# A change to a kernel

A Trainium2 kernel in raw Bass. Each change is traced through the code before it is run; then its result is given, and at the end why.

## The inputs

The reference program's inputs, by name, type and shape:

~~~text
dense_ctx: float32 [512, 16]
ids: int32 [512, 48]
tbl_0: float32 [1000, 32]
tbl_1: float32 [12500, 32]
tbl_2: float32 [1000, 32]
tbl_3: float32 [125000, 32]
tbl_4: float32 [1000, 32]
tbl_5: float32 [125000, 32]
tbl_6: float32 [1000, 32]
tbl_7: float32 [12500, 32]
tbl_8: float32 [12500, 32]
tbl_9: float32 [1000, 32]
tbl_10: float32 [1000, 32]
tbl_11: float32 [1000, 32]
tbl_12: float32 [125000, 32]
tbl_13: float32 [125000, 32]
tbl_14: float32 [1000, 32]
tbl_15: float32 [1250, 32]
tbl_16: float32 [125000, 32]
tbl_17: float32 [12500, 32]
tbl_18: float32 [1250, 32]
tbl_19: float32 [125000, 32]
tbl_20: float32 [1000, 32]
tbl_21: float32 [1000, 32]
tbl_22: float32 [1250, 32]
tbl_23: float32 [125000, 32]
tbl_24: float32 [12500, 32]
tbl_25: float32 [1000, 32]
tbl_26: float32 [12500, 32]
tbl_27: float32 [12500, 32]
tbl_28: float32 [1000, 32]
tbl_29: float32 [1000, 32]
tbl_30: float32 [1000, 32]
tbl_31: float32 [1000, 32]
tbl_32: float32 [1250, 32]
tbl_33: float32 [1000, 32]
tbl_34: float32 [1000, 32]
tbl_35: float32 [1000, 32]
tbl_36: float32 [1250, 32]
tbl_37: float32 [1000, 32]
tbl_38: float32 [1250, 32]
tbl_39: float32 [1000, 32]
tbl_40: float32 [1250, 32]
tbl_41: float32 [1250, 32]
tbl_42: float32 [1000, 32]
tbl_43: float32 [1000, 32]
tbl_44: float32 [1000, 32]
tbl_45: float32 [1000, 32]
tbl_46: float32 [1000, 32]
tbl_47: float32 [1000, 32]
W_top1: float32 [448, 512]
b_top1: float32 [512]
W_top2: float32 [512, 256]
b_top2: float32 [256]
W_top3: float32 [256, 1]
L0_rec_W1: float32 [2304, 128]
L0_rec_b1: float32 [128]
L0_rec_W2: float32 [6144, 128]
L0_rec_b2: float32 [128]
L0_rec_W3: float32 [6144, 128]
L0_rec_b3: float32 [128]
~~~

## The kernel

This version passes the check below. Parts that the changes do not touch are left out, as marked.

~~~python
from contextlib import ExitStack
import numpy as np
import concourse.bass as bass
import concourse.mybir as mybir
ROWS = [1000, 12500, 1000, 125000, 1000, 125000, 1000, 12500, 12500, 1000, 1000, 1000, 125000, 125000,
        1000, 1250, 125000, 12500, 1250, 125000, 1000, 1000, 1250, 125000, 12500, 1000, 12500, 12500,
        1000, 1000, 1000, 1000, 1250, 1000, 1000, 1000, 1250, 1000, 1250, 1000, 1250, 1250, 1000, 1000,
        1000, 1000, 1000, 1000]
F = len(ROWS)
E = 32
B = 512
P = 128
NB = B // P
TILES = NB * E
CTX = 16
SHIFTS = F // 2 + 1
PAIRS = F * (F + 1) // 2
KT = -(-PAIRS // P)
REST = PAIRS - (KT - 1) * P
COPIES = (0, 32, 64)
STACK = COPIES[-1] + REST
assert REST <= 32
Z = KT * P
Q = 4
BANKS = F // Q
RING = 5
HID1, HID2 = 512, 256
TAKES = ("ADADADADADAD", "DADADADADADD")
A_BANKS = [[n for n in range(BANKS) if t[n] == "A"] for t in TAKES]
D_BANKS = [[n for n in range(BANKS) if t[n] == "D"] for t in TAKES]
NA = [len(a) for a in A_BANKS]
PRODS, FMAS = [Q * len(a) for a in A_BANKS], [Q * len(d) for d in D_BANKS]
CHAINS = 2
SUMS = [n + 1 for n in NA]
CHUNKS = (1, 2, 0, 3)
GATHERS, SPREAD, GROUP = 2, 8, 12
W1_SETUP = 7
SETUP = W1_SETUP + 2 * BANKS
PAIR_BANK = (1, 0, 0)
PAIRS_AT = (12, 14, 17)
LAST_USER = [max(m for m in range(BANKS) if (BANKS + m) % RING == r) for r in range(RING)]
SCALE = 4
HALF_RANGE = 2.0 ** -13
SQUARE = 2.0 ** -8
TINY = 1e-30
TINY0 = 1e-15
EXPONENT = 0x7F800000
def build(nc, ids, tables, ctx_in, select, pairs_of, w_pair, w_pair_t, w2, w3, b_cin, wt1, bt1, wt2, bt2, wt3, out):
    f32, f16, i32, u32 = mybir.dt.float32, mybir.dt.float16, mybir.dt.int32, mybir.dt.uint32
    ALU, ACT, AX = mybir.AluOpType, mybir.ActivationFunctionType, mybir.AxisListType
    with ExitStack() as stack:
        def sb(name, shape, dt=f32):
            return stack.enter_context(nc.sbuf_tensor(name, shape, dt))
        def ps(name, shape, dt=f32):
            return stack.enter_context(nc.psum_tensor(name, shape, dt))
        def sem(name):
            return stack.enter_context(nc.semaphore(name))
        def wait(eng, s, value):
            if not (isinstance(value, int) and value <= 0):
                eng.wait_ge(s, value)
# ... lines 61 to 65 left out
        prods = [work[:, 0:n0].rearrange("p (a o) -> p a o", a=NA[0]),
                 work[:, n0:n0 + n1].rearrange("p (a o) -> p a o", a=NA[1])]
        zT = work[:, n0 + n1:n0 + n1 + Z].rearrange("p (t c) -> p t c", c=P)
        w1s = sb("w1s", [P, KT, P])
        w1b = sb("w1b", [P, KT, P])
        wsq = sb("wsq", [P, KT, P])
        wst, zst = sb("wst", [P, P], f16), sb("zst", [P, P], f16)
        sel = sb("sel", [2 * F, Z], f16)
        member = sb("member", [P, KT, F])
        xs0 = sb("xs0", [P, 2, F])
        x0hl = sb("x0hl", [P, 2, P], f16)
        x0T = sb("x0T", [P, P], f16)
        mx0, sc0 = sb("mx0", [P, 2, 2]), sb("sc0", [P, 2])
# ... lines 79 to 95 left out
        part = [sb(f"part{l}", [P, Q * P]) for l in (2, 3)]
# ... lines 97 to 116 left out
        misc = [ps(f"m{n}", [P, Q * P]) for n in range(2)]
# ... lines 118 to 127 left out
        s_setup = sem("setup_done")
        s_scaled = sem("weights_scaled_in_psum")
        s_xx = sem("xx_tiles")
        s_x0 = sem("x0_scale_steps")
        s_xs0, s_x0hi, s_x0lo = sem("x0_scaled"), sem("x0_hi"), sem("x0_lo")
        s_msq = sem("layer1_unit")
        s_x0pad = sem("x0_padded")
        s_x0t = sem("x0T_ready")
        s_zt, s_zts = sem("pair_sums_in_psum"), sem("squares_saved")
        s_zst = sem("stacked_squares_ready")
        s_mpsq = sem("x0_unit_squared")
        s_l1 = sem("layer1_in_psum")
        s_m = [sem(f"merged{l}") for l in (2, 3)]
        s_pre = [sem(f"pre{l}") for l in (1, 2, 3)]
        s_relu = [sem(f"relu{l}") for l in (1, 2)]
        s_scale = [sem(f"scale{l}_steps") for l in (1, 2)]
# ... lines 144 to 147 left out
        s_prod = [sem(f"products{l}") for l in (2, 3)]
        s_fma = [sem(f"fmas{l}") for l in (2, 3)]
        s_sum = [sem(f"sums{l}") for l in (2, 3)]
        s_pool = [sem(f"pooled{l}") for l in (1, 2, 3)]
        s_xc = [sem(f"xc{l}_ready") for l in (2, 3)]
        s_tt, s_tts, s_low, s_h1p, s_h1, s_h2p, s_h2, s_yp, s_ys, s_out = (
            sem(n) for n in ("hT_in_psum", "hT_saved", "low_ready", "h1_in_psum", "h1_ready", "h2_in_psum",
                             "h2_ready", "y_in_psum", "y_saved", "y_stored"))
        def bank_done(eng, layer, tile, n):
            if n in A_BANKS[layer]:
                wait(eng, s_prod[layer], tile * PRODS[layer] + Q * (A_BANKS[layer].index(n) + 1))
            else:
                wait(eng, s_fma[layer], tile * FMAS[layer] + Q * (D_BANKS[layer].index(n) + 1))
        def steps(eng, step):
            for v in range(-4, 1):
                step(v, v % 2)
            with eng.Fori(0, (TILES - 6) // 2) as pair:
                step(pair * 2 + 1, 1)
                step(pair * 2 + 2, 0)
            for v in range(TILES - 5, TILES):
                step(v, v % 2)
        def active(tile):
            return not isinstance(tile, int) or 0 <= tile < TILES
        block = stack.enter_context(nc.Block())
        @block.sync
        def _(sp):
            sp.dma_start(ids_sb[:], ids.rearrange("(b p) f -> p b f", p=P)).then_inc(s_ids, 16)
            sp.dma_start(w1s[:], w_pair).then_inc(s_in, 16)
            sp.dma_start(w1b[:], w_pair_t).then_inc(s_in, 16)
            sp.dma_start(member[:], pairs_of).then_inc(s_in, 16)
            for l in range(3):
                sp.dma_start(brow[:, l * P:(l + 1) * P], b_cin[l].rearrange("(a n) -> a n", a=1)).then_inc(s_in, 16)
            for l, w in enumerate((w2, w3)):
                for c in range(4):
                    n = F * P // 4
                    sp.dma_start(raw[l][:, c * n:(c + 1) * n], w[:, c * n:(c + 1) * n]).then_inc(s_w[l][c], 16)
            sp.dma_start(sel[:], select).then_inc(s_sel, 16)
            sp.dma_start(low[:, :, F:F + CTX], ctx_in.rearrange("(b p) c -> p b c", p=P)).then_inc(s_top, 16)
            sp.dma_start(wt1_sb[0:F, 0, :], wt1[0:F, :]).then_inc(s_top, 16)
            sp.dma_start(wt1_sb[F:F + CTX, 0, :], wt1[F + 3 * P:F + 3 * P + CTX, :]).then_inc(s_top, 16)
            sp.dma_start(wt1_sb[:, 1:4, :], wt1[F:F + 3 * P, :].rearrange("(c p) n -> p c n", p=P)).then_inc(s_top, 16)
            sp.dma_start(wt2_sb[:], wt2.rearrange("(c p) n -> p c n", p=P)).then_inc(s_top, 16)
            with nc.allow_non_contiguous_dma(reason="a few hundred bias and weight scalars"):
                sp.dma_start(wt3_sb[:], wt3.rearrange("(c p) n -> p (c n)", p=P)).then_inc(s_top, 16)
                sp.dma_start(bt1_sb[:], bt1.rearrange("(c p) -> p c", p=P)).then_inc(s_top, 16)
                sp.dma_start(bt2_sb[:], bt2.rearrange("(c p) -> p c", p=P)).then_inc(s_top, 16)
            def transpose_x0(t, parity):
                wait(sp, s_x0lo, t + 1)
                wait(sp, s_zt, t * 3)
                sp.dma_start(x0T[:], x0hl[:, parity, :], transpose=True).then_inc(s_x0t, 16)
            def transpose_x(l, t, parity):
                wait(sp, s_lo[l], t + 1)
                wait(sp, s_y[l], (t - 1) * BANKS)
                sp.dma_start(xT[l][:, parity, 0, :], hi[l][:], transpose=True).then_inc(s_xt[l], 16)
                sp.dma_start(xT[l][:, parity, 1, :], lo[l][:], transpose=True).then_inc(s_xt[l], 16)
            def step(v, parity):
                t0, t1, t2 = v + 3, v + 2, v + 1
                if active(t0):
                    transpose_x0(t0, 1 - parity)
                if active(t1):
                    transpose_x(0, t1, parity)
                if active(t2):
                    transpose_x(1, t2, 1 - parity)
            for v in range(-4, TILES):
                step(v, v % 2)
            sp.wait_ge(s_ys, 1)
            sp.dma_start(out.rearrange("n a -> a n"), y_sb[:]).then_inc(s_out, 16)
            sp.wait_ge(s_out, 16)
        @block.gpsimd
        def _(pool):
            def gather(b, fields, landed=None):
                for f in fields:
                    pool.indirect_dma_start(
                        emb[:, b, f, :], None, tables[f],
                        bass.IndirectOffsetOnAxis(ap=ids_sb[:, b, f:f + 1], axis=0)).then_inc(landed or s_gather[b], 16)
            def spread(b, e0, n):
                t0 = b * E + e0
                src = emb[:, b, :, e0:e0 + n].rearrange("p f e -> p e f")
                pool.wait_ge(s_gather[b], 16 * F)
                pool.tensor_copy(xx[:, t0:t0 + n, :], src).then_inc(s_xx, n)
            pool.memset(x0hl[:], 0.0).then_inc(s_x0pad, 1)
            pool.memset(eye32[:], 0.0).then_inc(s_const, 1)
            pool.memset(eye16[:], 0.0).then_inc(s_const, 1)
            pool.memset(ones[:], 1.0).then_inc(s_const, 1)
            pool.wait_ge(s_const, 3)
            for m in (eye32, eye16):
                pool.affine_select(out=m[:], in_=m[:], compare_op=ALU.not_equal, fill=1.0, base=0,
                                   pattern=[[-1, P]], channel_multiplier=1).then_inc(s_const, 1)
            pool.wait_ge(s_ids, 16)
            for f, landed in zip(range(0, F, GROUP), s_first):
                gather(0, range(f, f + GROUP), landed)
            def sums(layer, tile):
                s, done = s_sum[layer], tile * SUMS[layer]
                p, a = prods[layer], part[layer]
                def written(m):
                    wait(pool, s_prod[layer], tile * PRODS[layer] + (m + 1) * Q)
                wait(pool, s, done)
                written(1)
                pool.tensor_tensor(a[:], p[:, 0, :], p[:, 1, :], ALU.add).then_inc(s, 1)
                for m in range(2, NA[layer]):
                    written(m)
                    wait(pool, s, done + m - 1)
                    pool.tensor_tensor(a[:], a[:], p[:, m, :], ALU.add).then_inc(s, 1)
                n = NA[layer] - 1
                wait(pool, s, done + n)
                pool.tensor_tensor(a[:, 0:2 * P], a[:, 0:2 * P], a[:, 2 * P:4 * P], ALU.add).then_inc(s, 1)
                wait(pool, s, done + n + 1)
                wait(pool, s_m[layer], tile)
                pool.tensor_tensor(psum[layer][:], a[:, 0:P], a[:, P:2 * P], ALU.add).then_inc(s, 1)
            def x0_scaled(t):
                wait(pool, s_x0, t * 2 + SCALE)
                wait(pool, s_x0lo, t)
                pool.tensor_tensor(xs0[:], xx[:, bass.ds(t, 2), :], sc0[:].unsqueeze(2).to_broadcast([P, 2, F]),
                                   ALU.mult).then_inc(s_xs0, 2)
            def x0_lo(t):
                wait(pool, s_x0hi, t + 2)
                pool.tensor_tensor(x0hl[:, :, F:2 * F], xs0[:], x0hl[:, :, 0:F], ALU.subtract).then_inc(s_x0lo, 2)
            def step(v, parity, b=None, fields=(), columns=None):
                if parity == 0 and active(v + 4):
                    x0_scaled(v + 4)
                gather(b, fields[0:1])
                if active(v + 1):
                    sums(0, v + 1)
                if parity == 0 and active(v + 4):
                    x0_lo(v + 4)
                gather(b, fields[1:2])
                if columns:
                    spread(b, *columns)
                if active(v):
                    sums(1, v)
            for v in range(-4, 1):
                step(v, v % 2)
            for b in range(NB):
                v = b * E + 1
                if b + 1 < NB:
                    for f in range(0, F, GATHERS):
                        step(v, v % 2, b + 1, fields=range(f, f + GATHERS))
                        v += 1
                    for e in range(0, E, SPREAD):
                        step(v, v % 2, b + 1, columns=(e, SPREAD))
                        v += 1
                    end = (b + 1) * E
                else:
                    end = TILES - 6
                with pool.Fori(0, (end + 1 - v) // 2) as pair:
                    step(pair * 2 + v, 1)
                    step(pair * 2 + v + 1, 0)
            for v in range(TILES - 5, TILES):
                step(v, v % 2)
        @block.tensor
        def _(pe):
            pe.wait_ge(s_const, 5)
            pe.wait_ge(s_in, 6 * 16)
            nc.tensor.matmul(misc[1][:, 0:3 * P], ones[:], brow[:], start=True, stop=True).then_inc(s_wpe, 1)
            pe.wait_ge(s_setup, 1)
            for k in range(KT):
                ins = nc.tensor.matmul(misc[0][0:F, 0:P], member[:, k, :], w1s[:, k, :], start=k == 0, stop=k == KT - 1)
            ins.then_inc(s_wpe, 1)
            pe.wait_ge(s_wchain, 10)
            for g in range(2):
                ins = nc.tensor.transpose(misc[0][0:1, g * P:(g + 1) * P], wmax[:, 8 + g:9 + g], eye32[:])
            ins.then_inc(s_wpe, 1)
            pe.wait_ge(s_wchain, 13)
            nc.tensor.matmul(misc[1][:, 0:2], ones[:], wmaxr[:, 4:6], start=True, stop=True).then_inc(s_wpe, 1)
            pe.wait_ge(s_sel, 16)
            pe.wait_ge(s_setup, SETUP)
            def pair_sums(t, g):
                if g == 0:
                    wait(pe, s_x0t, (t + 1) * 16)
                    wait(pe, s_zts, (t - 1) * 3 + 1)
                elif g == 1:
                    wait(pe, s_pool[0], t + 1)
                else:
                    wait(pe, s_zts, t * 3 + 2)
                for k in range(4 * g, min(4 * g + 4, KT)):
                    ins = nc.tensor.matmul(misc[PAIR_BANK[g]][:, (k % 4) * P:(k % 4 + 1) * P],
                                           sel[:, k * P:(k + 1) * P], x0T[0:2 * F, :], start=True, stop=True)
                ins.then_inc(s_zt, 1)
            def layer1(t, c):
                if c == 0:
                    wait(pe, s_zts, t * 3 + 3)
                    wait(pe, s_zst, t + 1)
                for k in (2 * c, 2 * c + 1):
                    z, w = (zT[:, k, :], wsq[:, k, :]) if k < KT - 1 else (zst[0:STACK, :], wst[0:STACK, :])
                    ins = nc.tensor.matmul(misc[0][:, 0:P], z, w, start=k == 0, stop=k == KT - 1)
                if 2 * c + 2 == KT:
                    ins.then_inc(s_l1, 1)
            def y_item(layer, t, m, parity):
                if m == 0:
                    wait(pe, s_xt[layer], (t + 1) * 32)
                dst = ybank[(layer * BANKS + m) % RING]
                cols = slice(m * Q * P, (m + 1) * Q * P)
                for i, (a, w) in enumerate(((0, whi), (0, wlo), (1, whi))):
                    ins = nc.tensor.matmul(dst[:], xT[layer][:, parity, a, :], w[layer][:, cols], start=i == 0, stop=i == 2)
                ins.then_inc(s_y[layer], 1)
            def bank_free(v, n):
                for back, first in ((0, n - RING), (1, 2 * BANKS - 1)):
                    for i in range(first, -1, -1):
                        layer, tile = i // BANKS, v + 1 - i // BANKS - back
                        if i % RING == n % RING and active(tile):
                            return bank_done(pe, layer, tile, i % BANKS)
            def step(v, parity):
                t0, t1, t2, t3 = v + 3, v + 2, v + 1, v
                for n in range(2 * BANKS):
                    if n in PAIRS_AT and active(t0):
                        pair_sums(t0, PAIRS_AT.index(n))
                    if 1 <= n < 6 and active(t1):
                        layer1(t1, n - 1)
                    layer, tile = (0, t2) if n < BANKS else (1, t3)
                    if active(tile):
                        bank_free(v, n)
                        y_item(layer, tile, n % BANKS, (1 - parity, parity)[layer])
            steps(pe, step)
            last = TILES - 1
            pe.wait_ge(s_top, 8 * 16)
            for l in (0, 1):
                pe.wait_ge(s_pool[l], TILES + 1)
                bank_done(pe, 1, last, LAST_USER[l])
                for b in range(NB):
                    ins = nc.tensor.transpose(ybank[l][:, b * P:(b + 1) * P], pooled[:, b, l, :], eye32[:])
                ins.then_inc(s_tt, 1)
            pe.wait_ge(s_low, NB)
            bank_done(pe, 1, last, LAST_USER[2])
            for b in range(NB):
                ins = nc.tensor.transpose(ybank[2][0:F + CTX, b * P:(b + 1) * P], low[:, b, :], eye32[:])
            ins.then_inc(s_tt, 1)
            wait(pe, s_zts, TILES * 3)
            h1bank = [misc[0], misc[1], ybank[3], ybank[4]]
            bank_done(pe, 1, last, LAST_USER[3])
            bank_done(pe, 1, last, LAST_USER[4])
            for i, c in enumerate(CHUNKS):
                if i == 2:
                    pe.wait_ge(s_pool[2], TILES + 1)
                    for b in range(NB):
                        ins = nc.tensor.transpose(ends[:, b * P:(b + 1) * P], pooled[:, b, 2, :], eye32[:])
                    ins.then_inc(s_tt, 1)
                pe.wait_ge(s_tts, i + 1)
                k = F + CTX if c == 0 else P
                for m in range(HID1 // P):
                    ins = nc.tensor.matmul(h1bank[m][:], wt1_sb[0:k, c, m * P:(m + 1) * P], hT[0:k, c, :],
                                           start=i == 0, stop=c == 3)
                    if c == 3:
                        ins.then_inc(s_h1p, 1)
            for c in range(HID1 // P):
                pe.wait_ge(s_h1, c + 1)
                for m in range(HID2 // P):
                    ins = nc.tensor.matmul(ybank[m][:], wt2_sb[:, c, m * P:(m + 1) * P], h1[:, c, :],
                                           start=c == 0, stop=c == HID1 // P - 1)
                    if c == HID1 // P - 1:
                        ins.then_inc(s_h2p, 1)
            for c in range(HID2 // P):
                pe.wait_ge(s_h2, c + 1)
                ins = nc.tensor.matmul(ybank[2][0:1, :], wt3_sb[:, c:c + 1], h2[:, c, :],
                                       start=c == 0, stop=c == HID2 // P - 1)
            ins.then_inc(s_yp, 1)
        @block.scalar
        def _(act):
            act.wait_ge(s_wchain, 16)
            for l in range(2):
                nc.scalar.activation(whi[l][:], raw[l], ACT.Copy, scale=winv[:, 0:1]).then_inc(s_split, 1)
                for n in range(BANKS):
                    i = l * BANKS + n
                    if i >= RING:
                        act.wait_ge(s_setup, W1_SETUP + i - RING + 1)
                    nc.scalar.activation(ybank[i % RING][:], raw[l][:, n * Q * P:(n + 1) * Q * P], ACT.Copy,
                                         scale=winv[:, 0:1]).then_inc(s_scaled, 1)
            act.wait_ge(s_setup, SETUP)
            act.wait_ge(s_x0pad, 1)
            def products(layer, t, m, parity):
                a = A_BANKS[layer].index(m)
                bank = ybank[(layer * BANKS + m) % RING]
                if a == 0:
                    wait(act, s_xc[layer], t + 1)
                wait(act, s_y[layer], t * BANKS + m + 1)
                wait(act, s_sum[layer], (t - 1) * SUMS[layer] + max(a, 1))
                for k in range(Q):
                    j = m * Q + k
                    nc.scalar.activation(prods[layer][:, a, k * P:(k + 1) * P], bank[:, k * P:(k + 1) * P],
                                         ACT.Copy, scale=xc[layer][:, parity, j:j + 1]).then_inc(s_prod[layer], 1)
            def x0_hi(t):
                wait(act, s_xs0, t + 2)
                wait(act, s_x0t, t * 16)
                nc.scalar.activation(x0hl[:, :, 0:F], xs0[:], ACT.Copy).then_inc(s_x0hi, 2)
            def x0_unit(t):
                wait(act, s_x0, t * 2 + 3)
                wait(act, s_pre[0], t)
                nc.scalar.activation(mpsq[:], mp0[:], ACT.Square).then_inc(s_mpsq, 2)
                wait(act, s_mpsq, t + 2)
                nc.scalar.activation(msq[:], mpsq[:], ACT.Copy, scale=zunit[:]).then_inc(s_msq, 2)
            def square_pairs(t, g):
                wait(act, s_zt, t * 3 + g + 1)
                if g == 0:
                    wait(act, s_l1, t)
                n = min(4, KT - 1 - 4 * g)
                if g == 2:
                    rest = misc[PAIR_BANK[g]][0:STACK, n * P:(n + 1) * P]
                    nc.scalar.activation(zst[0:STACK, :], rest, ACT.Square, scale=SQUARE)
                    nc.scalar.activation(misc[PAIR_BANK[g]][0:STACK, (n + 1) * P:(n + 2) * P], rest, ACT.Square,
                                         scale=SQUARE)
                nc.scalar.activation(zT[:, 4 * g:4 * g + n, :].rearrange("p t c -> p (t c)"),
                                     misc[PAIR_BANK[g]][:, 0:n * P], ACT.Square, scale=SQUARE).then_inc(s_zts, 1)
            def relu(l, t):
                wait(act, s_pre[l], t + 1)
                wait(act, s_scale[l], t * SCALE)
                nc.scalar.activation(outp[l], outp[l], ACT.Relu, accum_out=tot[l][:, 0:1]).then_inc(s_relu[l], 1)
            def hi_part(l, t):
                wait(act, s_scale[l], t * SCALE + 4)
                wait(act, s_fma[l], (t - 1) * FMAS[l])
                wait(act, s_xt[l], t * 32)
                nc.scalar.activation(hi[l][:], outp[l], ACT.Copy, scale=sc[l][:]).then_inc(s_hi[l], 1)
            def columns(l, t, parity):
                nc.scalar.activation(xc[l][:, parity, :], xx[:, bass.ds(t, 1), :].rearrange("p a f -> p (a f)"),
                                     ACT.Copy, scale=mpw[l][:]).then_inc(s_xc[l], 1)
            def step(v, parity):
                t0, t1, t2, t3 = v + 3, v + 2, v + 1, v
                other = 1 - parity
                for n in range(2 * BANKS):
                    if n in A_BANKS[0] and active(t2):
                        products(0, t2, n, other)
                    if n - BANKS in A_BANKS[1] and active(t3):
                        products(1, t3, n - BANKS, parity)
                    if n == 4 and active(t1):
                        relu(0, t1)
                    if n == 6 and parity == 1 and active(v + 3):
                        x0_unit(v + 3)
                    if n == 10 and parity == 0 and active(v + 4):
                        x0_hi(v + 4)
                    if n == 8 and active(t1):
                        hi_part(0, t1)
                        columns(0, t1, parity)
                    if n in PAIRS_AT and active(t0):
                        square_pairs(t0, PAIRS_AT.index(n))
                    if n == 17 and active(t2):
                        relu(1, t2)
                    if n == 21 and active(t2):
                        hi_part(1, t2)
                        columns(1, t2, other)
            steps(act, step)
            for i, c in enumerate(CHUNKS):
                k = F + CTX if c == 0 else P
                act.wait_ge(s_tt, i + 1)
                nc.scalar.activation(hT[0:k, c, :], (ybank[2], ybank[0], ybank[1], ends)[c][0:k, :], ACT.Copy).then_inc(s_tts, 1)
            act.wait_ge(s_top, 8 * 16)
            h1bank = [misc[0], misc[1], ybank[3], ybank[4]]
            for m in range(HID1 // P):
                act.wait_ge(s_h1p, m + 1)
                nc.scalar.activation(h1[:, m, :], h1bank[m][:], ACT.Relu, bias=bt1_sb[:, m:m + 1]).then_inc(s_h1, 1)
            for m in range(HID2 // P):
                act.wait_ge(s_h2p, m + 1)
                nc.scalar.activation(h2[:, m, :], ybank[m][:], ACT.Relu, bias=bt2_sb[:, m:m + 1]).then_inc(s_h2, 1)
            act.wait_ge(s_yp, 1)
            nc.scalar.activation(y_sb[:], ybank[2][0:1, :], ACT.Copy).then_inc(s_ys, 1)
        @block.vector
        def _(dve):
            for l in range(3):
                nc.vector.memset(pooled[:, :, l, :], 0.0).then_inc(s_pool[l], 1)
            def raw_max(l):
                for c in range(4):
                    dve.wait_ge(s_w[l][c], 16)
                    n = F * P // 4
                    nc.vector.tensor_reduce(wmax[:, 4 * l + c:4 * l + c + 1], raw[l][:, c * n:(c + 1) * n], axis=AX.X,
                                            op=ALU.max, apply_absolute_value=True).then_inc(s_wchain, 1)
            dve.wait_ge(s_in, 6 * 16)
            nc.vector.tensor_tensor(w1s[:], w1s[:], w1b[:], ALU.add).then_inc(s_setup, 1)
            dve.wait_ge(s_setup, 1)
            nc.vector.tensor_scalar(wsq[:], w1s[:], 0.5, None, ALU.mult).then_inc(s_setup, 1)
            dve.wait_ge(s_wpe, 1)
            nc.vector.tensor_copy(bcin[:].rearrange("p l o -> p (l o)"), misc[1][:, 0:3 * P]).then_inc(s_setup, 1)
            raw_max(0)
            dve.wait_ge(s_wpe, 2)
            dve.wait_ge(s_setup, 2)
            nc.vector.scalar_tensor_tensor(wsq[0:F, 0, :], misc[0][0:F, 0:P], -0.5, w1s[0:F, 0, :], ALU.mult,
                                           ALU.add).then_inc(s_setup, 1)
            dve.wait_ge(s_setup, 4)
            nc.vector.tensor_reduce(wmax[:, 9:10], wsq[:].rearrange("p t o -> p (t o)"), axis=AX.X, op=ALU.max,
                                    apply_absolute_value=True).then_inc(s_wchain, 1)
            raw_max(1)
            dve.wait_ge(s_wchain, 9)
            nc.vector.tensor_reduce(wmax[:, 8:9], wmax[:, 0:8], axis=AX.X, op=ALU.max).then_inc(s_wchain, 1)
            dve.wait_ge(s_wpe, 3)
            nc.vector.tensor_reduce(wmaxr[:, 0:2], misc[0][0:1, 0:2 * P].rearrange("p (g n) -> p g n", g=2), axis=AX.X,
                                    op=ALU.max).then_inc(s_wchain, 1)
            dve.wait_ge(s_wchain, 11)
            nc.vector.tensor_scalar(wmaxr[:, 2:4], wmaxr[:, 0:2], TINY, HALF_RANGE, ALU.max, ALU.mult).then_inc(s_wchain, 1)
            dve.wait_ge(s_wchain, 12)
            nc.vector.tensor_scalar(wmaxr[:, 4:6].bitcast(u32), wmaxr[:, 2:4].bitcast(u32), EXPONENT, None,
                                    ALU.bitwise_and).then_inc(s_wchain, 1)
            dve.wait_ge(s_wpe, 4)
            nc.vector.tensor_copy(wpow[:], misc[1][:, 0:2]).then_inc(s_wchain, 1)
            dve.wait_ge(s_wchain, 14)
            nc.vector.reciprocal(winv[:], wpow[:]).then_inc(s_wchain, 1)
            nc.vector.tensor_scalar(zunit[:], wpow[:, 1:2], SQUARE ** -2, None, ALU.mult).then_inc(s_wchain, 1)
            dve.wait_ge(s_wchain, 15)
            nc.vector.tensor_scalar(wsq[:], wsq[:], winv[:, 1:2], None, ALU.mult).then_inc(s_setup, 1)
            dve.wait_ge(s_setup, 5)
            nc.vector.tensor_copy(wst[:], wsq[:, KT - 1, :]).then_inc(s_setup, 1)
            dve.wait_ge(s_setup, 6)
            rows = slice(COPIES[2], COPIES[2] + REST)
            nc.vector.tensor_tensor(wst[rows, :], wsq[rows, KT - 1, :], wst[rows, :], ALU.subtract).then_inc(s_setup, 1)
            for i in range(2 * BANKS):
                l, n = i // BANKS, i % BANKS
                cols = slice(n * Q * P, (n + 1) * Q * P)
                dve.wait_ge(s_scaled, i + 1)
                nc.vector.tensor_tensor(wlo[l][:, cols], ybank[i % RING][:], whi[l][:, cols],
                                        ALU.subtract).then_inc(s_setup, 1)
            def spread(g, e0, e1):
                fields = slice(g * GROUP, (g + 1) * GROUP)
                return nc.vector.tensor_copy(xx[:, e0:e1, fields], emb[:, 0, fields, e0:e1].rearrange("p f e -> p e f"))
# ... lines 556 to 561 left out
            def x0_scale(t, i):
                s, done = s_x0, t * 2
                if i == 0:
                    wait(dve, s_xx, t + 2)
                    nc.vector.tensor_reduce(mx0[:, 0, :], xx[:, bass.ds(t, 2), :], axis=AX.X, op=ALU.max,
                                            apply_absolute_value=True).then_inc(s, 1)
                elif i == 1:
                    wait(dve, s, done + 1)
                    nc.vector.tensor_scalar(mx0[:, 1, :], mx0[:, 0, :], TINY0, HALF_RANGE, ALU.max, ALU.mult).then_inc(s, 1)
                elif i == 2:
                    wait(dve, s, done + 2)
                    wait(dve, s_msq, t)
                    nc.vector.tensor_scalar(mp0[:].bitcast(u32), mx0[:, 1, :].bitcast(u32), EXPONENT, None,
                                            ALU.bitwise_and).then_inc(s, 1)
                else:
                    wait(dve, s, done + 3)
                    wait(dve, s_xs0, t)
                    nc.vector.reciprocal(sc0[:], mp0[:]).then_inc(s, 1)
            def stacked_lo(t):
                rows = slice(COPIES[1], COPIES[1] + REST)
                wait(dve, s_zts, t * 3 + 3)
                nc.vector.tensor_tensor(zst[rows, :], misc[0][rows, 2 * P:3 * P], zst[rows, :],
                                        ALU.subtract).then_inc(s_zst, 1)
            def fma(layer, t, q, parity):
                m, k = D_BANKS[layer][q // Q], q % Q
                j, c = m * Q + k, k % CHAINS
                if q == 0:
                    wait(dve, s_xc[layer], t + 1)
                if k == 0:
                    wait(dve, s_y[layer], t * BANKS + m + 1)
                y = ybank[(layer * BANKS + m) % RING][:, k * P:(k + 1) * P]
                col = xc[layer][:, parity, j:j + 1]
                mine = acc[layer][:, c * P:(c + 1) * P]
                if q == 0:
                    ins = nc.vector.scalar_tensor_tensor(mine, y, col, bcin[:, layer + 1, :], ALU.mult, ALU.add)
                elif q < CHAINS:
                    ins = nc.vector.tensor_scalar(mine, y, col, None, ALU.mult)
                else:
                    wait(dve, s_fma[layer], t * FMAS[layer] + q - CHAINS + 1)
                    dst = chain_end[layer][c] if q >= FMAS[layer] - CHAINS else mine
                    ins = nc.vector.scalar_tensor_tensor(dst, y, col, mine, ALU.mult, ALU.add)
                ins.then_inc(s_fma[layer], 1)
            def merge(layer, t, i):
                if i == 0:
                    wait(dve, s_fma[layer], (t + 1) * FMAS[layer] - 1)
                    wait(dve, s_sum[layer], (t + 1) * SUMS[layer])
                    nc.vector.tensor_tensor(msum[layer][:], chain_end[layer][0], psum[layer][:],
                                            ALU.add).then_inc(s_m[layer], 1)
                else:
                    wait(dve, s_fma[layer], (t + 1) * FMAS[layer])
                    wait(dve, s_m[layer], t + 1)
                    nc.vector.tensor_tensor(outp[layer + 1], chain_end[layer][1], msum[layer][:],
                                            ALU.add).then_inc(s_pre[layer + 1], 1)
            def pre1(t, parity):
                wait(dve, s_l1, t + 1)
                wait(dve, s_msq, t + 1)
                nc.vector.scalar_tensor_tensor(outp[0], outp[0], msq[:, parity:parity + 1], bcin[:, 0, :], ALU.mult,
                                               ALU.add).then_inc(s_pre[0], 1)
            def scale(l, t, i):
                s, done = s_scale[l], t * SCALE
                if i == 0:
                    wait(dve, s_relu[l], t + 1)
                    nc.vector.tensor_scalar(tot[l][:, 1:2], tot[l][:, 0:1], TINY, HALF_RANGE, ALU.max,
                                            ALU.mult).then_inc(s, 1)
                elif i == 1:
                    wait(dve, s, done + 1)
                    nc.vector.tensor_scalar(mp[l][:].bitcast(u32), tot[l][:, 1:2].bitcast(u32), EXPONENT, None,
                                            ALU.bitwise_and).then_inc(s, 1)
                elif i == 2:
                    wait(dve, s, done + 2)
                    wait(dve, s_hi[l], t)
                    nc.vector.reciprocal(sc[l][:], mp[l][:]).then_inc(s, 1)
                else:
                    wait(dve, s_xc[l], t)
                    nc.vector.tensor_scalar(mpw[l][:], mp[l][:], wpow[:, 0:1], None, ALU.mult).then_inc(s, 1)
            def lo_part(l, t):
                wait(dve, s_hi[l], t + 1)
                wait(dve, s_xt[l], t * 32)
                nc.vector.scalar_tensor_tensor(lo[l][:], outp[l], sc[l][:], hi[l][:], ALU.mult,
                                               ALU.subtract).then_inc(s_lo[l], 1)
            def over_e(l, t):
                wait(dve, s_pre[l], t + 1)
                wait(dve, s_pool[l], t + 1)
                dst = pooled[:, bass.ds(t >> 5, 1), l, :].rearrange("p a o -> p (a o)")
                nc.vector.scalar_tensor_tensor(dst, outp[l], 0.0, dst, ALU.max, ALU.add).then_inc(s_pool[l], 1)
            def x0_over_e(b):
                nc.vector.tensor_reduce(low[:, b, 0:F], emb[:, b, :, :], axis=AX.X, op=ALU.add).then_inc(s_low, 1)
            def step(v, parity):
                t1, t2, t3 = v + 2, v + 1, v
                other = 1 - parity
                if isinstance(v, int) and v == TILES - 1:
                    x0_over_e(NB - 1)
                for n in range(2 * BANKS):
                    layer, m = n // BANKS, n % BANKS
                    if m not in D_BANKS[layer]:
                        continue
                    for k in range(Q):
                        if active((t2, t3)[layer]):
                            fma(layer, (t2, t3)[layer], D_BANKS[layer].index(m) * Q + k, (other, parity)[layer])
                        if n == 1 and parity == 0 and active(v + 4):
                            x0_scale(v + 4, k)
                        if n == 5 and active(t3 - 1):
                            if k == 0:
                                merge(1, t3 - 1, 0)
                            if k == 2:
                                merge(1, t3 - 1, 1)
                        if n == 3 and k == 3 and active(t1):
                            pre1(t1, parity)
                        if n == 7 and active(t1):
                            scale(0, t1, k)
                        if n == 9 and active(t1):
                            if k == 1:
                                lo_part(0, t1)
                            if k == 3:
                                over_e(0, t1)
                        if n == 11 and k == 0 and active(t3 - 1):
                            over_e(2, t3 - 1)
                        if n == 16 and active(t2):
                            if k == 1:
                                merge(0, t2, 0)
                            if k == 3:
                                merge(0, t2, 1)
                        if n == 20 and active(t2):
                            scale(1, t2, k)
                        if n == 22 and k == 0 and active(t1 + 1):
                            stacked_lo(t1 + 1)
                        if n == 22 and active(t2):
                            if k == 1:
                                lo_part(1, t2)
                            if k == 3:
                                over_e(1, t2)
                    if n == 14 and isinstance(v, int) and TILES - NB <= v < TILES - 1:
                        x0_over_e(v - TILES + NB)
            steps(dve, step)
            for i in range(2):
                merge(1, TILES - 1, i)
            over_e(2, TILES - 1)
def pair_rows():
    pairs = [(i, (i + d) % F) for d in range(SHIFTS) for i in range(F)][:PAIRS]
    first = np.array([i * F + j for i, j in pairs])
    second = np.array([j * F + i for i, j in pairs])
    return first, second
def kernel(**inputs):
# ... lines 705 to 708 left out
    def given(name, a):
        a = np.ascontiguousarray(a)
        arrays[name] = a
        return nc.dram_tensor(name, a.shape, mybir.dt.from_np(a.dtype), kind="ExternalInput").ap()
    first, second = pair_rows()
    w1 = np.asarray(inputs["L0_rec_W1"])
    def copied(a):
        for c in COPIES[1:]:
            a[Z - P + c:Z - P + c + REST] = a[Z - P:Z - P + REST]
        return a
    def by_tile(a):
        return a.reshape(KT, P, -1).transpose(1, 0, 2)
    def weights(rows, off_diagonal):
        w = np.zeros((Z, P), w1.dtype)
        w[off_diagonal:PAIRS] = w1[rows[off_diagonal:]]
        return by_tile(copied(w))
# ... lines 725 to 745 left out
    out = nc.dram_tensor("out", (B, 1), mybir.dt.float32, kind="ExternalOutput").ap()
# ... lines 747 to 750 left out
~~~

## The check

Each version is built for the chip and then run in the instruction-level simulator with its race detector on. The run must end, and the outputs must be finite and agree with the reference within bounds. A version can fail by a data race, a semaphore race, a deadlock, NaN or inf, wrong values, a read of memory that it has not written, or a refusal by the build. The simulator fills memory that was never written with NaN and refuses most reads of bytes that still belong to an earlier tile.

## Change 1, to the kernel above

~~~diff
--- before.py
+++ after.py
@@ -31,10 +31,13 @@
 NA = [len(a) for a in A_BANKS]
 PRODS, FMAS = [Q * len(a) for a in A_BANKS], [Q * len(d) for d in D_BANKS]
 CHAINS = 2
-SUMS = [n + 1 for n in NA]
+SUMS = [n - 1 for n in NA]
+ADDED = 2
 CHUNKS = (1, 2, 0, 3)
 GATHERS, SPREAD, GROUP = 2, 8, 12
-W1_SETUP = 7
+W1_SETUP = 8
+KF = KT - 1
+L1_PASSES = 3 * KF + 1
 SETUP = W1_SETUP + 2 * BANKS
 PAIR_BANK = (1, 0, 0)
 PAIRS_AT = (12, 14, 17)
@@ -69,7 +72,9 @@
         w1s = sb("w1s", [P, KT, P])
         w1b = sb("w1b", [P, KT, P])
         wsq = sb("wsq", [P, KT, P])
-        wst, zst = sb("wst", [P, P], f16), sb("zst", [P, P], f16)
+        w1h, w1l = sb("w1h", [P, KT, P], f16), sb("w1l", [P, KF, P], f16)
+        zh, zl = sb("zh", [P, KF, P], f16), sb("zl", [P, KF, P], f16)
+        wst, zst = w1h[:, KF, :], sb("zst", [P, P], f16)
         sel = sb("sel", [2 * F, Z], f16)
         member = sb("member", [P, KT, F])
         xs0 = sb("xs0", [P, 2, F])
@@ -134,7 +139,8 @@
         s_x0pad = sem("x0_padded")
         s_x0t = sem("x0T_ready")
         s_zt, s_zts = sem("pair_sums_in_psum"), sem("squares_saved")
-        s_zst = sem("stacked_squares_ready")
+        s_zst, s_zl = sem("stacked_squares_ready"), sem("squares_lo")
+        s_dma = [sem(f"products{l}_added") for l in (2, 3)]
         s_mpsq = sem("x0_unit_squared")
         s_l1 = sem("layer1_in_psum")
         s_m = [sem(f"merged{l}") for l in (2, 3)]
@@ -201,13 +207,13 @@
                 sp.dma_start(xT[l][:, parity, 0, :], hi[l][:], transpose=True).then_inc(s_xt[l], 16)
                 sp.dma_start(xT[l][:, parity, 1, :], lo[l][:], transpose=True).then_inc(s_xt[l], 16)
             def step(v, parity):
-                t0, t1, t2 = v + 3, v + 2, v + 1
+                t0, t1, t3 = v + 3, v + 2, v
+                if active(t3):
+                    transpose_x(1, t3, parity)
                 if active(t0):
                     transpose_x0(t0, 1 - parity)
                 if active(t1):
                     transpose_x(0, t1, parity)
-                if active(t2):
-                    transpose_x(1, t2, 1 - parity)
             for v in range(-4, TILES):
                 step(v, v % 2)
             sp.wait_ge(s_ys, 1)
@@ -236,24 +242,37 @@
             pool.wait_ge(s_ids, 16)
             for f, landed in zip(range(0, F, GROUP), s_first):
                 gather(0, range(f, f + GROUP), landed)
-            def sums(layer, tile):
-                s, done = s_sum[layer], tile * SUMS[layer]
+            def written(layer, tile, m):
+                wait(pool, s_prod[layer], tile * PRODS[layer] + (m + 1) * Q)
+            def add_by_dma(layer, tile):
+                p = prods[layer]
+                written(layer, tile, 2 * ADDED - 1)
+                pool.dma_start(p[:, 0:ADDED, :], p[:, ADDED:2 * ADDED, :], accum_op=ALU.add).then_inc(s_dma[layer], 16)
+            def sum_rest(layer, tile):
+                wait(pool, s_sum[layer], tile * SUMS[layer])
+                for m in range(2 * ADDED + 1, NA[layer]):
+                    written(layer, tile, m)
+                    pool.tensor_tensor(part[layer][:], prods[layer][:, m - 1, :], prods[layer][:, m, :],
+                                       ALU.add).then_inc(s_sum[layer], 1)
+            def sum_all(layer, tile):
+                s, n = s_sum[layer], tile * SUMS[layer] + NA[layer] - 2 * ADDED - 1
                 p, a = prods[layer], part[layer]
-                def written(m):
-                    wait(pool, s_prod[layer], tile * PRODS[layer] + (m + 1) * Q)
-                wait(pool, s, done)
-                written(1)
-                pool.tensor_tensor(a[:], p[:, 0, :], p[:, 1, :], ALU.add).then_inc(s, 1)
-                for m in range(2, NA[layer]):
-                    written(m)
-                    wait(pool, s, done + m - 1)
-                    pool.tensor_tensor(a[:], a[:], p[:, m, :], ALU.add).then_inc(s, 1)
-                n = NA[layer] - 1
-                wait(pool, s, done + n)
+                wait(pool, s_dma[layer], (tile + 1) * 16)
+                if NA[layer] == 2 * ADDED + 1:
+                    written(layer, tile, 2 * ADDED)
+                wait(pool, s, n)
+                for m in range(ADDED):
+                    rest = p[:, 2 * ADDED, :] if m == 0 and NA[layer] == 2 * ADDED + 1 else a[:]
+                    pool.tensor_tensor(a[:], rest, p[:, m, :], ALU.add).then_inc(s, 1)
+                    n += 1
+                    wait(pool, s, n)
                 pool.tensor_tensor(a[:, 0:2 * P], a[:, 0:2 * P], a[:, 2 * P:4 * P], ALU.add).then_inc(s, 1)
-                wait(pool, s, done + n + 1)
+                wait(pool, s, n + 1)
                 wait(pool, s_m[layer], tile)
                 pool.tensor_tensor(psum[layer][:], a[:, 0:P], a[:, P:2 * P], ALU.add).then_inc(s, 1)
+            def squares_lo(t):
+                wait(pool, s_zts, t * 3 + 3)
+                pool.tensor_tensor(zl[:], zT[:, 0:KF, :], zh[:], ALU.subtract).then_inc(s_zl, 1)
             def x0_scaled(t):
                 wait(pool, s_x0, t * 2 + SCALE)
                 wait(pool, s_x0lo, t)
@@ -263,18 +282,27 @@
                 wait(pool, s_x0hi, t + 2)
                 pool.tensor_tensor(x0hl[:, :, F:2 * F], xs0[:], x0hl[:, :, 0:F], ALU.subtract).then_inc(s_x0lo, 2)
             def step(v, parity, b=None, fields=(), columns=None):
+                t0, t2, t3 = v + 3, v + 1, v
+                if active(t3 - 1):
+                    sum_all(1, t3 - 1)
+                if active(t2):
+                    add_by_dma(0, t2)
                 if parity == 0 and active(v + 4):
                     x0_scaled(v + 4)
-                gather(b, fields[0:1])
-                if active(v + 1):
-                    sums(0, v + 1)
+                gather(b, fields)
                 if parity == 0 and active(v + 4):
                     x0_lo(v + 4)
-                gather(b, fields[1:2])
+                if active(t2):
+                    sum_rest(0, t2)
+                    sum_all(0, t2)
+                if active(t3):
+                    add_by_dma(1, t3)
+                if active(t0):
+                    squares_lo(t0)
                 if columns:
                     spread(b, *columns)
-                if active(v):
-                    sums(1, v)
+                if active(t3):
+                    sum_rest(1, t3)
             for v in range(-4, 1):
                 step(v, v % 2)
             for b in range(NB):
@@ -286,14 +314,10 @@
                     for e in range(0, E, SPREAD):
                         step(v, v % 2, b + 1, columns=(e, SPREAD))
                         v += 1
-                    end = (b + 1) * E
-                else:
-                    end = TILES - 6
-                with pool.Fori(0, (end + 1 - v) // 2) as pair:
-                    step(pair * 2 + v, 1)
-                    step(pair * 2 + v + 1, 0)
-            for v in range(TILES - 5, TILES):
-                step(v, v % 2)
+                while v < min((b + 1) * E + 1, TILES):
+                    step(v, v % 2)
+                    v += 1
+            sum_all(1, TILES - 1)
         @block.tensor
         def _(pe):
             pe.wait_ge(s_const, 5)
@@ -323,14 +347,19 @@
                     ins = nc.tensor.matmul(misc[PAIR_BANK[g]][:, (k % 4) * P:(k % 4 + 1) * P],
                                            sel[:, k * P:(k + 1) * P], x0T[0:2 * F, :], start=True, stop=True)
                 ins.then_inc(s_zt, 1)
+            l1_passes = [(zh, w1h, k) for k in range(KF)] + [(zh, w1l, k) for k in range(KF)] + \
+                [(zst, wst, None)] + [(zl, w1h, k) for k in range(KF)]
             def layer1(t, c):
                 if c == 0:
                     wait(pe, s_zts, t * 3 + 3)
                     wait(pe, s_zst, t + 1)
-                for k in (2 * c, 2 * c + 1):
-                    z, w = (zT[:, k, :], wsq[:, k, :]) if k < KT - 1 else (zst[0:STACK, :], wst[0:STACK, :])
-                    ins = nc.tensor.matmul(misc[0][:, 0:P], z, w, start=k == 0, stop=k == KT - 1)
-                if 2 * c + 2 == KT:
+                for i in range(L1_PASSES * c // 5, L1_PASSES * (c + 1) // 5):
+                    if i == 2 * KF + 1:
+                        wait(pe, s_zl, t + 1)
+                    z, w, k = l1_passes[i]
+                    z, w = (z[0:STACK, :], w[0:STACK, :]) if k is None else (z[:, k, :], w[:, k, :])
+                    ins = nc.tensor.matmul(misc[0][:, 0:P], z, w, start=i == 0, stop=i == L1_PASSES - 1)
+                if c == 4:
                     ins.then_inc(s_l1, 1)
             def y_item(layer, t, m, parity):
                 if m == 0:
@@ -419,7 +448,7 @@
                 if a == 0:
                     wait(act, s_xc[layer], t + 1)
                 wait(act, s_y[layer], t * BANKS + m + 1)
-                wait(act, s_sum[layer], (t - 1) * SUMS[layer] + max(a, 1))
+                wait(act, s_sum[layer], t * SUMS[layer])
                 for k in range(Q):
                     j = m * Q + k
                     nc.scalar.activation(prods[layer][:, a, k * P:(k + 1) * P], bank[:, k * P:(k + 1) * P],
@@ -438,12 +467,15 @@
                 wait(act, s_zt, t * 3 + g + 1)
                 if g == 0:
                     wait(act, s_l1, t)
-                n = min(4, KT - 1 - 4 * g)
+                    wait(act, s_zl, t)
+                n = min(4, KF - 4 * g)
                 if g == 2:
                     rest = misc[PAIR_BANK[g]][0:STACK, n * P:(n + 1) * P]
                     nc.scalar.activation(zst[0:STACK, :], rest, ACT.Square, scale=SQUARE)
                     nc.scalar.activation(misc[PAIR_BANK[g]][0:STACK, (n + 1) * P:(n + 2) * P], rest, ACT.Square,
                                          scale=SQUARE)
+                nc.scalar.activation(zh[:, 4 * g:4 * g + n, :].rearrange("p t c -> p (t c)"),
+                                     misc[PAIR_BANK[g]][:, 0:n * P], ACT.Square, scale=SQUARE)
                 nc.scalar.activation(zT[:, 4 * g:4 * g + n, :].rearrange("p t c -> p (t c)"),
                                      misc[PAIR_BANK[g]][:, 0:n * P], ACT.Square, scale=SQUARE).then_inc(s_zts, 1)
             def relu(l, t):
@@ -477,11 +509,11 @@
                         columns(0, t1, parity)
                     if n in PAIRS_AT and active(t0):
                         square_pairs(t0, PAIRS_AT.index(n))
-                    if n == 17 and active(t2):
+                    if n == 22 and active(t2):
                         relu(1, t2)
-                    if n == 21 and active(t2):
-                        hi_part(1, t2)
-                        columns(1, t2, other)
+                    if n == 1 and active(t3):
+                        hi_part(1, t3)
+                        columns(1, t3, parity)
             steps(act, step)
             for i, c in enumerate(CHUNKS):
                 k = F + CTX if c == 0 else P
@@ -540,10 +572,11 @@
             dve.wait_ge(s_wchain, 15)
             nc.vector.tensor_scalar(wsq[:], wsq[:], winv[:, 1:2], None, ALU.mult).then_inc(s_setup, 1)
             dve.wait_ge(s_setup, 5)
-            nc.vector.tensor_copy(wst[:], wsq[:, KT - 1, :]).then_inc(s_setup, 1)
+            nc.vector.tensor_copy(w1h[:], wsq[:]).then_inc(s_setup, 1)
             dve.wait_ge(s_setup, 6)
+            nc.vector.tensor_tensor(w1l[:], wsq[:, 0:KF, :], w1h[:, 0:KF, :], ALU.subtract).then_inc(s_setup, 1)
             rows = slice(COPIES[2], COPIES[2] + REST)
-            nc.vector.tensor_tensor(wst[rows, :], wsq[rows, KT - 1, :], wst[rows, :], ALU.subtract).then_inc(s_setup, 1)
+            nc.vector.tensor_tensor(wst[rows, :], wsq[rows, KF, :], wst[rows, :], ALU.subtract).then_inc(s_setup, 1)
             for i in range(2 * BANKS):
                 l, n = i // BANKS, i % BANKS
                 cols = slice(n * Q * P, (n + 1) * Q * P)
@@ -660,15 +693,17 @@
                             fma(layer, (t2, t3)[layer], D_BANKS[layer].index(m) * Q + k, (other, parity)[layer])
                         if n == 1 and parity == 0 and active(v + 4):
                             x0_scale(v + 4, k)
-                        if n == 5 and active(t3 - 1):
+                        if n == 3 and active(t3):
                             if k == 0:
-                                merge(1, t3 - 1, 0)
-                            if k == 2:
-                                merge(1, t3 - 1, 1)
+                                lo_part(1, t3)
+                            if k == 1:
+                                over_e(1, t3)
                         if n == 3 and k == 3 and active(t1):
                             pre1(t1, parity)
                         if n == 7 and active(t1):
                             scale(0, t1, k)
+                        if n == 9 and k % 2 == 0 and active(t3 - 1):
+                            merge(1, t3 - 1, k // 2)
                         if n == 9 and active(t1):
                             if k == 1:
                                 lo_part(0, t1)
@@ -676,20 +711,12 @@
                                 over_e(0, t1)
                         if n == 11 and k == 0 and active(t3 - 1):
                             over_e(2, t3 - 1)
-                        if n == 16 and active(t2):
-                            if k == 1:
-                                merge(0, t2, 0)
-                            if k == 3:
-                                merge(0, t2, 1)
-                        if n == 20 and active(t2):
-                            scale(1, t2, k)
+                        if n == 20 and k % 2 == 1 and active(t2):
+                            merge(0, t2, k // 2)
                         if n == 22 and k == 0 and active(t1 + 1):
                             stacked_lo(t1 + 1)
-                        if n == 22 and active(t2):
-                            if k == 1:
-                                lo_part(1, t2)
-                            if k == 3:
-                                over_e(1, t2)
+                        if n == 23 and active(t2):
+                            scale(1, t2, k)
                     if n == 14 and isinstance(v, int) and TILES - NB <= v < TILES - 1:
                         x0_over_e(v - TILES + NB)
             steps(dve, step)
~~~

### Trace

1. The hunks in order.
- Constants: `SUMS = [n - 1 ...]`, `ADDED = 2`, `W1_SETUP = 8`, `KF = 9`, `L1_PASSES = 28`. NA = [6, 5], so SUMS = [5, 4].
- New f16 SBUF tensors `w1h`, `w1l`, `zh`, `zl`; `wst` becomes `w1h[:, KF, :]`.
- New semaphores `s_zl` and `s_dma`.
- Sync: `transpose_x(1, ...)` moves to tile v, first in the step.
- Pool: `sums` becomes `add_by_dma`, `sum_rest`, `sum_all`; `squares_lo` is new (prods, part, s_sum, s_dma, zl).
- Pool: the step is reordered and `Fori` is unrolled.
- PE: `layer1` runs 28 f16 passes into `misc[0][:, 0:P]`.
- ACT: the `s_sum` wait in `products` changes; a Square into `zh`; a wait on `s_zl`.
- ACT: `relu(1)` at n=22; `hi_part(1)` and `columns(1)` at n=1 of the next step.
- DVE setup: `w1h` and `w1l`.
- DVE step: `lo_part(1)` and `over_e(1)` at n=3, `merge(1)` at 9, `merge(0)` at 20, `scale(1)` at 23.

2. Do the counts on `s_sum` match SUMS? Layer 0: `range(5, 6)` gives one add, p4+p5; `sum_all` starts at n = 5t+1 and adds 2+1+1, total 5. Layer 1: `range(5, 5)` is empty; n = 4t, p4+p0, then +p1 and two folds, total 4. The DMA folds p2 and p3 into p0 and p1, so all slices are summed. Both counts agree.

3. Is the accumulating DMA ordered? It waits `written(..., 3)`, which is 16 products of the tile. It is issued from GpSimd, where the Trainium skill page "DMA: Bandwidth & Descriptors" places accumulation. ACT meanwhile writes only slices 4 and 5. `sum_all` waits `s_dma >= (tile+1)*16`. The next tile's products wait `s_sum >= t*SUMS`, which follows that wait, so one DMA is in flight per semaphore and slices 0 to 3 are free before reuse. `part` reuse is covered by `wait(pool, s_sum[layer], tile * SUMS[layer])` in `sum_rest`.

4. Setup count: s_setup increments are w1s, wsq, bcin, stt, scale, w1h, w1l, wst, which is 8. `w1l` reads `w1h[:, 0:KF]` and the `wst` subtraction touches slice KF, both behind `wait_ge(s_setup, 6)`. PE waits SETUP = 32 before the first pass.

5. `zh` and `zl`. `zh` carries no increment; the following `zT` activation on the same queue increments `s_zts`, the pattern the skill page "PSUM — Partial Sum Buffer" supports only by strict FIFO of ScalarE, with no data dependency between the two. Readers wait `s_zts >= 3t+3`. Overwrite of `zh` and `zT` at g=0 waits `s_l1 >= t` and `s_zl >= t`. Pool overwrites `zl` for tile t after `s_zts >= 3t+3`, which follows ACT's `s_l1 >= t`. PE reads `zl` from pass 19 behind `s_zl >= t+1`. Chunk bounds are 0, 5, 11, 16, 22, 28, so pass 19 falls in c=3 and the increment in c=4.

6. Does the new ACT wait close a cycle? `products(1, v)` first runs at n=13 of step v and needs `s_sum[1] >= 4v`, from `sum_all(1, v-1)` at the head of Pool step v. That needs `s_m[1] >= v-1`, from `merge(1, v-2)` in DVE step v-1, and products from step v-1. `products(0, v+1)` at n=0 needs `sum_all(0, v)` from Pool step v-1, which needs `merge(0, v-1)` from step v-2. Both point backwards.

7. Moved layer-1 chain. TAKES[1] gives D banks 0, 2, 4, 6, 8, 10, 11, so n = 12, 14, 16, 18, 20, 22, 23 are DVE slots; n = 1, 3, 7, 9, 11 are D in layer 0. `merge(0, v+1)` at n=20 needs `sum_all(0, v+1)` in Pool step v, which needs products up to n=10. ACT `relu(1)` at n=22 follows its products at n=21; DVE `scale(1)` at n=23 waits `s_relu`. `scale(1, t, 3)` waits `s_xc[1] >= t`, from ACT n=1 of the same step. `hi_part(1, v)` at n=1 waits scale 4v+4 from step v-1. DVE n=3 `lo_part(1, v)`, then Sync `transpose_x(1, v)`, then PE n=12. PE n=12 comes after `pair_sums(v+3, 0)`, needing `transpose_x0(v+3)`, issued after `transpose_x(1, v)`; it waits `s_x0lo >= v+4`. For even v, `x0_lo(v+2)` ran in step v-2 giving v+4. For odd v, `x0_lo(v+3)` ran in step v-1 giving v+5. No cycle there.

8. Pool order within a step. `add_by_dma(0, v+1)` waits for ACT n=6, then `x0_scaled(v+4)`, which ACT's `x0_hi` at n=10 needs; ACT reaches n=6 without it. `x0_lo` waits for n=10, `sum_rest` also. `add_by_dma(1)` waits for n=19, `squares_lo` for n=17. DVE `merge(1, v-1)` at n=9 needs `sum_all(1, v-1)`, first in the step. `spread(b + 1)` runs at v = 32b+25 to 32b+28 as before, ahead of `x0_scale(32b+32)` at v = 32b+28: columns 0 to 7 landed at 32b+25. The last step v=127 runs, and `sum_all(1, 127)` follows.

9. Does the later `merge(0)` or `over_e(1)` break reuse of `outp[1]`, `chain_end`, `msum`? Their definitions are left out (partly left out: kernel). `merge(0, t, 1)` writes `outp[1]` in step t-1, n=20. The last readers for tile t-1 are `hi_part(1)` at ACT n=1 and `lo_part`, `over_e` at DVE n=3 of the same step; `lo_part` waited `s_hi`. DVE waits on `s_fma` of later DVE instructions lie between. `chain_end[1]` is written at n=23 and read at n=9 of the next step, before the next write. `chain_end[0]` is written at n=11 and read at n=20. `outp[2]` is written at n=9, k=2, and read at n=11 behind `s_pre[2]`.

10. PSUM banks of those buffers. The printed lines show `ends` as a full bank beside five ybanks and two misc banks, but not what it holds. `over_e(1, v)` reads `outp[1]` after ACT's relu and hi, ordered through `s_hi`. `hi_part(1)` overlaps nothing printed in PSUM. The placement is unseen, so no finding rests on it.

11. `xc[1]` parity: `columns(1, t3, parity)` writes the slot read by tile v in step v with `parity`, behind `s_xc[1] >= t+1`. Earlier readers of that slot, tile v-2, are covered by `s_fma[1] >= (t-1)*FMAS` in `hi_part`. `xT[1]` parity matches PE's `parity` for layer 1; overwrite waits `s_y >= (t-1)*BANKS`. `hi[1]` overwrite waits `s_xt >= t*32`. `mpw[1]` is read by `columns` after `s_scale >= 4t+4`.

12. Semaphore `s_xt[1]` and `s_x0t` keep their counts. `x0hl` rewrite in `x0_hi(t)` waits `s_x0t >= t*16`, with tile t-1 transposed in Sync step t-4, behind `transpose_x(1, t-4)`, which needs DVE n=3 only.

13. Space and precision. Growth is 2560 + 3×2304 − 256 = 9216 bytes per partition; the total cannot be formed because most allocations are left out. Squares stay at most (2^15·2^-8)² = 2^14, inside f16. The dropped lo×lo term is second order.

14. Weighing. No printed wait forms a cycle, the counts agree, and every new buffer is written before its first read. The riskiest new access is the accumulating DMA on `prods`, closed by `written(layer, tile, 2 * ADDED - 1)` before it and `wait(act, s_sum[layer], t * SUMS[layer])` after it. Remaining risks are the unseen bank placement and the SBUF total. The version is expected to pass.

Verdict before the run: it passes the check (chance of passing: 62 in 100).

### Result

The version passed the check. It also gave the right result on a Trainium2 chip.

## Why change 1 passed

A near version failed with a data race:

~~~text
PsumBankConflict: PSUM bank conflict (core 0): PE WRITE(m0) and the earlier DVE READ(m0) both use PSUM bank 5, partitions 32-63, and nothing orders them: the earlier instruction is DVE instruction #61 and engine PE is only synchronized with DVE instructions through #60.
Prior Instruction I-8871 : DVE TensorTensor wait:S[squares_saved]>=3 out=[dt.float16@zst_set+4096:[[128, 24], [1, 128]]] in=[dt.float32@m0_set+16640:[[512, 24], [1, 128]], dt.float16@zst_set+4096:[[128, 24], [1, 128]]] op=AluOpType.subtract  update:S[stacked_squares_ready]++1
[cut]
~~~

From that version to this one:

~~~diff
--- before.py
+++ after.py
@@ -353,7 +353,6 @@
                 if c == 0:
                     wait(pe, s_zts, t * 3 + 3)
+                    wait(pe, s_zst, t + 1)
                 for i in range(L1_PASSES * c // 5, L1_PASSES * (c + 1) // 5):
-                    if i == 2 * KF:
-                        wait(pe, s_zst, t + 1)
                     if i == 2 * KF + 1:
                         wait(pe, s_zl, t + 1)
~~~

The tightest place is the PSUM bank `misc[0]`, which the rewritten `layer1` shares with `stacked_lo`. For g == 2, `PAIR_BANK[2]` is 0 and n = 1, so ScalarE leaves fp32 squares in `misc[0][0:STACK, 2 * P:3 * P]`. VectorE reads rows 32 to 55 there. `layer1` writes `misc[0][:, 0:P]` on all 128 partitions. The columns differ, but bank and quadrant are the same. The Trainium skill page "PSUM — Partial Sum Buffer" gives the rule: two engines on one bank and quadrant collide even at disjoint columns, with status 1004 and wrong data.

The line that keeps it right is `wait(pe, s_zst, t + 1)` under `if c == 0`. It holds pass 0 until that read completes. `wait(pe, s_zts, t * 3 + 3)` orders nothing here, because it releases PE and `stacked_lo` alike.

The near version waits only at `i == 2 * KF`, pass 18, where `zst` is the operand. For tile 0, where no `bank_free` wait runs in the step, passes 0 to 17 then write the bank unordered. Its message names I-8871, the subtract that updates `stacked_squares_ready`, on `m0`, partitions 32-63, with 24 rows, which is REST. Its wait `squares_saved>=3` makes it tile 0. The PE write is cut from the message; in program order, pass 0 of `layer1` is the next PE write to `m0` after `pair_sums(0, 2)`. No chip run of the near version is shown. The right chip result of this version covers one run's timing.

The trace in hindsight. The forecast was right. It missed the tightest risk: no step examines `misc[0]` between `stacked_lo` and `layer1`, or names `wait(pe, s_zst, t + 1)`. Steps 2, 3 and 5 to 8 closed the counts, the accumulating DMA and the cycles, and step 14 ranked the DMA riskiest. Step 13's bound holds: scaled inputs stay below 2^14, a sum of two stays within 2^15, and its scaled square within 2^14. Step 12's "needs DVE n=3 only" leaves out `wait(sp, s_y[l], (t - 1) * BANKS)`, which earlier steps already satisfy, so its conclusion stands. Steps 9, 10 and 13 rested on left-out lines. The pass settles SBUF space, and for the simulator the bank placement of `outp`.

To carry over. When a matmul group is rewritten in a PSUM bank that another engine reads at other columns, check that the wait on that reader stands before the group's first matmul, not only before the pass that consumes the reader's output.
